# A change to a kernel

A Trainium2 kernel in raw Bass. Each change is traced through the code before it is run; then its result is given, and at the end why.

## The inputs

From the reference program:

~~~python
kernel_name = 'mk_cond_seq_d4_seqx_r8_38a781'
~~~

The reference program's inputs, by name, type and shape:

~~~text
x: float32 [32, 128, 144]
cond_1152: float32 [32, 144]
L0_cond_w_adaln: float32 [144, 864]
L0_cond_b_adaln: float32 [864]
L0_cond_w_qkv: float32 [144, 432]
L0_cond_b_qkv: float32 [432]
L0_cond_w_proj: float32 [144, 144]
L0_cond_b_proj: float32 [144]
L0_cond_w_gate: float32 [144, 4]
L0_cond_w1: float32 [4, 144, 576]
L0_cond_b1: float32 [4, 576]
L0_cond_w2: float32 [4, 576, 144]
L0_cond_b2: float32 [4, 144]
L1_cond_W_qkv: float32 [144, 432]
L1_cond_b_qkv: float32 [432]
L1_cond_W_proj: float32 [144, 144]
L1_cond_b_proj: float32 [144]
L1_cond_W_fc1: float32 [144, 576]
L1_cond_b_fc1: float32 [576]
L1_cond_W_fc2: float32 [576, 144]
L1_cond_b_fc2: float32 [144]
L1_cond_W_ada: float32 [144, 864]
L1_cond_b_ada: float32 [864]
L2_cond_g1: float32 [1]
L2_cond_g2: float32 [1]
L2_cond_qkv_w: float32 [432, 144]
L2_cond_qkv_b: float32 [432]
L2_cond_qg: float32 [1]
L2_cond_kg: float32 [1]
L2_cond_proj_w: float32 [144, 144]
L2_cond_proj_b: float32 [144]
L2_cond_fc1_w: float32 [576, 144]
L2_cond_fc1_b: float32 [576]
L2_cond_fc2_w: float32 [144, 576]
L2_cond_fc2_b: float32 [144]
L2_cond_ada_w: float32 [864, 144]
L2_cond_ada_b: float32 [864]
L3_cond_qkv_w: float32 [144, 432]
L3_cond_qkv_b: float32 [432]
L3_cond_proj_w: float32 [144, 144]
L3_cond_proj_b: float32 [144]
L3_cond_fc1_w: float32 [144, 576]
L3_cond_fc1_b: float32 [576]
L3_cond_fc2_w: float32 [576, 144]
L3_cond_fc2_b: float32 [144]
L3_cond_ada_w: float32 [144, 864]
L3_cond_ada_b: float32 [864]
~~~

## The kernel

This version passes the check below. Parts that the changes do not touch are left out, as marked.

~~~python
import math
from contextlib import ExitStack
from functools import partial
import concourse.bass as bass
from concourse import mybir
F32 = mybir.dt.float32
F32R = mybir.dt.float32r
BF16 = mybir.dt.bfloat16
I32 = mybir.dt.int32
ALU = mybir.AluOpType
ACT = mybir.ActivationFunctionType
AX = mybir.AxisListType
B, T, C = 32, 128, 144
H, D = 16, 9
HID = 576
E = 4
L = 4
G = 4
NG = B // G
TG = G * T
CM = 128
CR_CH = C - CM
REM = 4 * CR_CH + 2
# ... lines 24 to 26 left out
TB = T // H
# ... lines 28 to 31 left out
PAD = 128 - TAIL
VS = D + 1
VW = H * VS + 32
CR = 64
# ... lines 36 to 40 left out
UNITS = 8
AHEAD = 5
# ... lines 43 to 56 left out
def turned_at(l, g):
    return 16 * l + 3 + g if g < 7 else None
# ... lines 59 to 63 left out
def prepared_mlp(l, g):
    m, nxt = 16 * l + 8, 16 * l + 16
# ... lines 66 to 74 stand in the diff
    l, which, g = k // 16, k % 16 // 8, k % 8
# ... lines 76 to 78 left out
def build(nc, io):
    ctx = ExitStack()
    with ctx:
        def sb(name, shape, dt=F32):
            return ctx.enter_context(nc.sbuf_tensor(name, shape, dt))
        def sem(name):
            return ctx.enter_context(nc.semaphore(name))
        X = sb("X", [T, B, C])
        ident = sb("ident", [128, 128])
        maskb = sb("maskb", [TB, 2, T], BF16)
        identb = sb("identb", [128, 128], BF16)
        masks = sb("masks", [128, 2])
        gains = sb("gains", [128, 4])
        g12 = sb("g12", [128, 2])
        mhalf = sb("mhalf", [128, G])
        si = sb("si", [128, B])
        sir = sb("sir", [CR_CH + 1, B])
        wqkv = sb("wqkv", [CM, L, 3 * C])
        wproj = sb("wproj", [CM, L, C])
        wfc1_t = sb("wfc1", [CM, E * HID + PAD])
        wfc1 = wfc1_t[:, 0:E * HID].rearrange("p (e n) -> p e n", e=E)
        wfc2 = sb("wfc2", [128, E, KT, C])
        wgate = sb("wgate", [CM, E])
        rqkv = sb("rqkv", [REM, L, 3 * C], F32R)
        rproj = sb("rproj", [REM, L, C], F32R)
        rfc1_t = sb("rfc1", [REM, E * HID + PAD], F32R)
        rfc1 = rfc1_t[:, 0:E * HID].rearrange("p (e n) -> p e n", e=E)
        rgate = sb("rgate", [REM - 2, E], F32R)
        modm = sb("modm", [CM, L, 4, B])
        modr = sb("modr", [REM - 2, L, 4, B])
# ... lines 109 to 117 left out
        hr = sb("hr", [REM, 3, TG], F32R)
        parts = sb("parts", [QK_ROWS, 3, 3, TG], BF16)
# ... lines 120 to 122 left out
        negm = sb("negm", [T, G, 2, 64], BF16)
        mT = sb("mT", [128, G, T], BF16)
        pick = sb("pick", [128, 8, T], BF16)
        prob = sb("prob", [T, 4, 512])
        V = sb("V", [T, 3, G, VW])
        OT = sb("OT", [128, 2, 4, T])
# ... lines 129 to 133 left out
        onr = sb("onr", [REM, TG], F32R)
# ... lines 135 to 146 left out
        prob_f = prob[:].rearrange("p a n -> p (a n)")
        hid_f = hid[:].rearrange("p k t -> p (k t)")
        def by_token(n):
# ... lines 150 to 167 stand in the diff
        bank = [ctx.enter_context(nc.psum_tensor(f"bank{i}", [128, 512], F32)) for i in range(8)]
        qk_scr = nc.dram_tensor("qk_scr", [2, 2, 3, D, H, TG], BF16, kind="Internal").ap()
# ... lines 170 to 181 stand in the diff
        q_g = [sem("q_g0"), sem("q_g1")]
        s_ada, s_ht, s_hr, s_qk, s_qt = sem("s_ada"), sem("s_ht"), sem("s_hr"), sem("s_qk"), sem("s_qt")
        s_v, s_sm, s_mt, s_st, s_pv = sem("s_v"), sem("s_sm"), sem("s_mt"), sem("s_st"), sem("s_pv")
        s_otok, s_ont, s_onr, s_pj = sem("s_otok"), sem("s_ont"), sem("s_onr"), sem("s_pj")
        s_fc1, s_y, s_lg, s_vt = sem("s_fc1"), sem("s_y"), sem("s_lg"), sem("s_vt")
        a_si, a_gt, a_ht, a_p1, a_qt = sem("a_si"), sem("a_gt"), sem("a_ht"), sem("a_p1"), sem("a_qt")
        a_sq, a_exp, a_v, a_ot, a_ont = sem("a_sq"), sem("a_exp"), sem("a_v"), sem("a_ot"), sem("a_ont")
        a_gelu, a_ha, a_oa, a_vt = sem("a_gelu"), sem("a_ha"), sem("a_oa"), sem("a_vt")
        d_set, d_wa, d_ws, d_mod, d_stat = sem("d_set"), sem("d_wa"), sem("d_ws"), sem("d_mod"), sem("d_stat")
        d_mv, d_hm, d_hr, d_rep = sem("d_mv"), sem("d_hm"), sem("d_hr"), sem("d_rep")
        d_r1, d_sm, d_mt, d_rec = sem("d_r1"), sem("d_sm"), sem("d_mt"), sem("d_rec")
        d_on, d_onr, d_gate, d_ss = sem("d_on"), sem("d_onr"), sem("d_gate"), sem("d_ss")
        d_nw, d_qn, d_top, d_cw, d_y = sem("d_nw"), sem("d_qn"), sem("d_top"), sem("d_cw"), sem("d_y")
# ... lines 195 to 200 stand in the diff
            chunks += [("qkv", l), ("proj", l)]
        NEAR = 2
        EARLY = len(chunks)
# ... lines 204 to 208 left out
        def staged(i):
            return i % NST if i < EARLY else i - EARLY
# ... lines 211 to 219 left out
        y_base = [8 * sum(Y_OF[:l]) for l in range(L + 1)]
        def operand(l, side, n, U, s, i):
# ... lines 222 to 226 left out
            at = (G * c + b) * TG
# ... lines 228 to 273 stand in the diff
                sp.dma_start(wfc1[:, at, :], w1[0:CM, :]).then_inc(done, 16)
                sp.dma_start(wfc2[:, at, 0:KT - 1, :], w2[0:128 * (KT - 1), :].rearrange("(k p) c -> p k c", p=128)) \
# ... lines 276 to 294 stand in the diff
                sp.dma_start(gbuf[:, i1 % 2, :, :].rearrange("t b c -> t (b c)"),
                             gate_scr[l, w, G * g:G * g + G, :].rearrange("b c -> (b c)").unsqueeze(0)
                             .to_broadcast([T, G * C])).then_inc(q_g[i1 % 2], 16)
            def write_parts(l, n):
# ... lines 299 to 302 left out
                for m in range(3):
# ... lines 304 to 306 left out
                    for side in range(2):
# ... lines 308 to 316 left out
                        for part in range(3):
                            sp.dma_start(tok_scr[p, side, :, :, part, a:b].rearrange("c b d h w -> (d h) (c b) w"),
# ... lines 319 to 328 stand in the diff
                    sp.wait_ge(s_v, CR + 2 * 26)
# ... lines 330 to 352 left out
            def masks_in():
                sp.wait_ge(s_st, CR + 16 * 24)
                sp.wait_ge(s_sm, CR + 16 * 24)
                for r in range(3):
                    for s in range(2):
                        for side in range(2):
                            row = 64 * s + KS
                            sp.dma_start(qk[row:row + TB, side, r].rearrange("r h t -> r (h t)")
                                         .rearrange("r (x t) -> r x t", t=T),
                                         maskb[:, side, :].unsqueeze(1).to_broadcast([TB, 8 * G, T])) \
                                .then_inc(q_mask, 16)
# ... lines 364 to 374 stand in the diff
                for g in range(8):
                    if g < 6:
                        write_parts(l, n0 + g + 2)
                        read_parts(l, n0 + g + 2)
# ... lines 379 to 389 stand in the diff
                    masks_in()
                for g in range(8):
# ... lines 392 to 401 left out
                    if l == 3:
# ... lines 403 to 409 stand in the diff
            sp.wait_ge(q_out, 16 * NG)
# ... lines 411 to 437 stand in the diff
                for b in range(G):
                    mm = pe.transpose(bank[o][:, T * b:T * b + T], xn[:, i % 2, b, 0:CM], ident[:])
                mm.then_inc(s_ht, 1)
# ... lines 441 to 450 left out
            def q_and_k(l, n, m, o):
                out = bank[o][0:QK_ROWS, :]
                if l == 2:
                    pe.wait_ge(d_qn, CR + 8 * (n - 16) + (8 if m else 4))
                    qs, _ = by_token(n)
                    for b in range(G):
                        mm = pe.transpose(out[:, T * b:T * b + T], qs[:, b, QK_ROWS * m:QK_ROWS * m + QK_ROWS], ident[:])
                    mm.then_inc(s_qk, 1)
                    return
                k = 16 * l + n % 8
                cols = slice(QK_ROWS * m, QK_ROWS * m + QK_ROWS)
                wait_normed(k)
                h, r = hT[:, slot_of(k), :], hr[:, slot_of(k), :]
                if l == 3:
                    h, r = (x.rearrange("c (b i y z) -> c y b i z", b=G, i=TB, y=4) for x in (h, r))
                pe.matmul(out, wqkv[:, l, cols], h, start=True, stop=False)
                pe.matmul(out, rqkv[:, l, cols], r, start=False, stop=True).then_inc(s_qk, 1)
# ... lines 468 to 497 left out
            def scores_for_max(l, U):
                n = U // UNITS
                pe.wait_ge(d_sm, CR + 2 * U)
                if U % UNITS == 0:
                    for s in range(2):
                        pe.wait_ge(q_r[n % 3][s], fetched(n))
                for i in range(4):
                    for s in range(2):
                        mm = pe.matmul(bank[s][:, T * i:T * i + T], operand(l, 0, n, U, s, i),
                                       operand(l, 1, n, U, s, i), start=True, stop=True)
                        if i == 3:
                            mm.then_inc(s_sm, 1)
# ... lines 510 to 550 left out
            def on_rem(n, o):
                pe.wait_ge(g_ox, CR + n + 1)
                for b in range(G):
# ... lines 554 to 559 stand in the diff
                    out, at = bank[o][:, C * (b % 2):C * (b % 2) + C], slice(T * b, T * b + T)
                    pe.matmul(out, OnT[:, at], wproj[:, l, :], start=True, stop=False)
                    mm = pe.matmul(out, onr[:, at], rproj[:, l, :], start=False, stop=True)
# ... lines 563 to 605 stand in the diff
                    pe.wait_ge(d_hm, CR + 4 * (NTH[m0 + 2] + 1))
                start_layer(l)
                for g in range(8):
                    n, m = n0 + g, m0 + g
                    new = turned_at(l, g)
                    for u in range(UNITS):
                        U = UNITS * n + u
# ... lines 613 to 728 left out
            def mlp(l):
# ... lines 730 to 832 left out
                def after_seq(g, b):
# ... lines 834 to 837 left out
                    if l == 1 and g in (4, 6):
                        n = N + (g - 4) // 2
                        o = 7 - b % 2
                        if b == 0:
                            pe.wait_ge(d_hm, CR + 4 * (NTH[first_of] + 1))
                        elif b == 1:
                            pe.wait_ge(a_ht, CR + 4 * (NTH[first_of] + 1))
# ... lines 845 to 850 stand in the diff
# ... lines 851 to 859 left out
                for g in range(8):
# ... lines 861 to 864 left out
                    for e in range(E if l == 0 else 1):
                        f0 = fc1_base[l] + FC1_OF[l] * g + KT * e
                        for t in range(KT):
                            first(e, f0, h, (t,))
                            if e == 0:
# ... lines 870 to 876 stand in the diff
                            project(l, N - 1, 1, 7)
                if l == 1:
                    pe.wait_ge(d_hm, CR + 4 * (NTH[M + 2] + 1))
# ... lines 880 to 882 left out
                    for b in range(G):
                        if b < 2:
                            pe.wait_ge(d_r1, CR + 3 * (N + 1) + 2 + b)
# ... lines 886 to 895 stand in the diff
        @block.scalar
        def _(act):
            for x in (a_si, a_gt, a_ht, a_p1, a_qt, a_sq, a_exp, a_v, a_ot, a_ont, a_gelu, a_ha, a_oa,
                      a_vt):
                act.sem_inc(x, CR)
# ... lines 901 to 906 stand in the diff
                                   scale=modm[:, l, 2 * w + 1, at:at + 1], bias=modm[:, l, 2 * w, at:at + 1]) \
                        .then_inc(a_ht, 1)
# ... lines 909 to 962 left out
            def out_rem(n, o):
                act.wait_ge(s_onr, CR + n + 1)
                act.wait_ge(d_onr, CR + n)
                act.activation(ohi[:], bank[o][0:REM - 2, :], ACT.Copy).then_inc(a_oa, 1)
# ... lines 967 to 986 stand in the diff
                    n, m = n0 + g, m0 + g
                    new = turned_at(l, g)
                    q0 = 2 if l == 2 else 0
                    for u in range(UNITS):
                        U = UNITS * n + u
# ... lines 992 to 1018 left out
            def mlp(l):
# ... lines 1020 to 1068 left out
                if l == 1:
                    part1(N + 1, 1, 7)
                    part1(N + 1, 2, 6)
# ... lines 1072 to 1093 stand in the diff
                n = WIDTH[what]
                rows = REM - 2 if what == "gate" else REM
                if i < EARLY:
                    dve.wait_ge(q_st[i % NST],
                                sum((16 if chunks[x][0] == "gate" else 32) for x in range(i % NST, i + 1, NST)))
                else:
                    dve.wait_ge(q_late[i - EARLY], 32)
                st = stage[0:rows, staged(i), 0:n]
                out = rgate[:] if what == "gate" else SPLIT[what][:, slot(what, k), :]
                dve.wait_ge(d_ws, CR + (i if i < EARLY else i + 1))
                dve.tensor_copy(wtmp[0:rows, 0:n], st).then_inc(d_wa, 1)
                dve.wait_ge(d_wa, CR + i + 1)
                dve.scalar_tensor_tensor(out, wtmp[0:rows, 0:n].bitcast(F32), masks[0:rows, 1:2], st,
                                         ALU.mult, ALU.add).then_inc(d_ws, 1)
# ... lines 1108 to 1110 left out
            def stats(k, seqs=range(G)):
                i, g = NTH[k], k % 8
                if k >= 8:
                    dve.wait_ge(g_x, CR + 2 * (k - 7))
                dve.wait_ge(d_mv, CR + 4 * i)
                for b in seqs:
                    dve.bn_stats(stat[:, b, :], X[:, G * g + b, :]).then_inc(d_stat, 1)
                if i >= 2:
                    dve.wait_ge(*normal(ORDER[i - 2]))
                for b in seqs:
                    dve.wait_ge(d_stat, CR + 4 * i + b + 1)
                    dve.bn_aggr(mv[:, i % 2, b, :], stat[:, b, :]).then_inc(d_mv, 1)
            def normalise(k):
                i, l, g = NTH[k], k // 16, k % 8
                p = i % 2
                dve.wait_ge(g_rs, CR + i + 1)
                dve.wait_ge(d_mv, CR + 4 * (i + 1))
                dve.wait_ge(s_hr, CR + i - 1)
                dve.wait_ge(s_ht, CR + i - 1)
                for b in range(G):
                    x = X[:, G * g + b, :]
                    if l == 2:
                        dve.tensor_scalar(xn[:, p, b, :], x, rstd[:, p, b:b + 1], None, ALU.mult).then_inc(d_xn, 1)
                    else:
                        dve.tensor_scalar(xn[:, p, b, :], x, mv[:, p, b, 0:1], rstd[:, p, b:b + 1],
                                          ALU.subtract, ALU.mult).then_inc(d_xn, 1)
# ... lines 1137 to 1193 left out
            def head_max(l, U, s):
                n, u = U // UNITS, U % UNITS
                b = u // 2
                dve.wait_ge(s_sm, CR + 2 * U + s + 1)
                if u % 2 == 0 and s == 0:
                    dve.wait_ge(s_mt, CR + U // 2 - 3)
                dve.tensor_reduce(negm[:, b, s, 4 * (u % 2):4 * (u % 2) + 4],
                                  bank[s][:].rearrange("q (h k) -> q h k", k=T),
                                  AX.X, ALU.max, negate=True).then_inc(d_sm, 1)
# ... lines 1203 to 1228 left out
                return bank[o][:, 0:2 * C].rearrange("t (b c) -> t b c", b=2)
# ... lines 1230 to 1255 stand in the diff
                    n, m = n0 + g, m0 + g
                    new = turned_at(l, g)
                    nxt = turned_at(l, g + 1) if g < 6 else 16 * l + 8 + g - 4
                    q0 = 2 if l == 2 else 0
                    for u in range(UNITS):
                        U = UNITS * n + u
# ... lines 1262 to 1324 left out
            def mlp(l):
                m0, N = 16 * l + 8, 8 * l + 8
                def experts(g, e, q):
# ... lines 1328 to 1331 left out
                    for b in (2 * q, 2 * q + 1):
                        y = bank[4 + q][:, C * (b % 2):C * (b % 2) + C]
                        w = cw[:, b, e:e + 1]
                        if e == 0:
                            ins = dve.tensor_scalar(acc[:, b, :], y, w, None, ALU.mult)
                        else:
                            ins = dve.scalar_tensor_tensor(acc[:, b, :], y, w, acc[:, b, :], ALU.mult, ALU.add)
                    ins.then_inc(d_y, 1)
                for g in range(8):
                    i1 = m0 + g
                    if g == 0:
                        normed(4 * N - 1)
# ... lines 1344 to 1370 left out
                    if g == 0:
                        for q in range(2):
                            dve.wait_ge(s_pj, CR + 2 * N - 1 + q)
                            gated(m0 - 1, q, pair_of(6 + q))
                    if l == 0:
                        for e in range(1, E):
# ... lines 1377 to 1382 stand in the diff
                        gated(i1, q, acc[:, 2 * q:2 * q + 2, :] if l == 0 else pair_of(4 + q))
                if l == 1:
                    rest1(N + 1, 1, 7)
# ... lines 1386 to 1432 stand in the diff
            for l in range(1, L):
# ... lines 1434 to 1436 left out
        def _(pool):
            for x in (g_zero, g_set, g_ra, g_rb, g_rc, g_rd, g_rs, g_xn, g_xr, g_p2, g_p3, g_x, g_ew, g_ox):
                pool.sem_inc(x, CR)
            def prepare(k):
                factor(k)
                rows(k)
                copies(k)
# ... lines 1444 to 1479 left out
            def copies(k):
                i = NTH[k]
                p = i % 2
                pool.wait_ge(*normal(k))
                pool.wait_ge(s_hr, CR + i - 1)
                pool.tensor_copy(xr[:, p], xn[:, p, :, CM:C].unsqueeze(2).to_broadcast([T, G, 4, CR_CH])).then_inc(g_xr, 1)
# ... lines 1486 to 1496 left out
            def add_to_x(i1):
                g = i1 % 8
                for q in range(2):
                    pool.wait_ge(d_gate, CR + 2 * i1 + q + 1)
                    x = X[:, G * g + 2 * q:G * g + 2 * q + 2, :]
                    pool.tensor_tensor(x, x, gx[:, q, :, :], ALU.add).then_inc(g_x, 1)
# ... lines 1503 to 1514 stand in the diff
                    prepare(3)
# ... lines 1516 to 1562 left out
# ... lines 1563 to 1569 stand in the diff
class Inputs:
    pass
def kernel(**inputs):
# ... lines 1573 to 1577 left out
    def put(name, a):
        a = np.ascontiguousarray(a)
        arrays["in_" + name] = a
        return nc.dram_tensor("in_" + name, list(a.shape), F32, kind="ExternalInput").ap()
# ... lines 1582 to 1584 left out
    io = Inputs()
    io.x = given("x")
    io.cT = given("cond_1152", turned=True)
    io.ident = put("ident", np.eye(128, dtype=np.float32))
    masks = np.zeros((128, 2), np.float32)
    masks[CR_CH:2 * CR_CH, 0] = masks[3 * CR_CH:4 * CR_CH, 0] = -1.0
    masks[2 * CR_CH:4 * CR_CH, 1] = masks[REM - 1, 1] = -1.0
    io.masks = put("masks", masks)
    own = np.arange(T)[None, :] // 4 % TB == np.arange(TB)[:, None]
    io.block_mask = put("block_mask", np.stack([np.where(own, 0.0, MASK), own], axis=1).astype(np.float32))
    io.gains = [given("L2_cond_" + x) for x in ("g1", "g2", "qg", "kg")]
    ada = [("L0_cond_w_adaln", "L0_cond_b_adaln"), ("L1_cond_W_ada", "L1_cond_b_ada"),
           ("L2_cond_ada_w", "L2_cond_ada_b"), ("L3_cond_ada_w", "L3_cond_ada_b")]
# ... lines 1598 to 1616 left out
    ada, qkv, proj = pairs(ada, 2), qkv_pairs(qkv), pairs(proj, 2)
# ... lines 1618 to 1622 left out
    io.ada_w, io.ada_b = [w for w, _ in ada], [b for _, b in ada]
    io.qkv_w, io.proj_w = [w for w, _ in qkv], [w for w, _ in proj]
    io.gate_w = given("L0_cond_w_gate")
    def rest(what, k):
        if what == "gate":
            return io.gate_w[CM:C, :], None
        w, b = {"qkv": qkv, "proj": proj, "fc1": fc1}[what][k]
        return w[CM:C, :], b
    io.rest = rest
    io.mlp = lambda k: (fc1[k][0], fc2[k][0], fc2[k][1])
    io.out = nc.dram_tensor("out", [B, T, C], F32, kind="ExternalOutput").ap()
# ... lines 1634 to 1636 left out
~~~

## The check

Each version is built for the chip and then run in the instruction-level simulator with its race detector on. The run must end, and the outputs must be finite and agree with the reference within bounds. A version can fail by a data race, a semaphore race, a deadlock, NaN or inf, wrong values, a read of memory that it has not written, or a refusal by the build. The simulator fills memory that was never written with NaN and refuses most reads of bytes that still belong to an earlier tile.

## Change 1, to the kernel above

~~~diff
--- before.py
+++ after.py
@@ -66,9 +66,9 @@
     if l == L - 1:
         return {1: [m + 4], 2: [m + 5], 3: [m + 6], 4: [m + 7]}.get(g, [])
     return {0: [], 1: [m + 4], 2: [nxt], 3: [m + 5], 4: [m + 6, nxt + 1], 5: [m + 7], 6: [nxt + 2], 7: [nxt + 3]}[g]
-BY_POOL = [k for l in range(L) for k in ([0, 1, 2, 3] if l == 0 else []) + [turned_at(l, g) for g in range(1, 7)]
+BY_POOL = [k for l in range(L) for k in ([3] if l == 0 else []) + [turned_at(l, g) for g in range(1, 7)]
            + [16 * l + 10, 16 * l + 11]]
-BY_DVE = [k for l in range(L) for g in range(8) for k in prepared_mlp(l, g)]
+BY_DVE = [0, 1, 2] + [k for l in range(L) for g in range(8) for k in prepared_mlp(l, g)]
 NTH_POOL = {k: i for i, k in enumerate(BY_POOL)}
 NTH_DVE = {k: i for i, k in enumerate(BY_DVE)}
 def slot_of(k):
@@ -150,18 +150,21 @@
             room = prob_f if n < 18 else hid_f
             return (room[:, 0:G * 2 * C].rearrange("t (b n) -> t b n", b=G),
                     room[:, G * 2 * C:(G + 2) * 2 * C].rearrange("t (b n) -> t b n", b=2))
-        maskf = prob_f[0:TB, 0:2 * T].rearrange("p (a t) -> p a t", a=2)
+        wfc2_f = wfc2[:].rearrange("p e k c -> p (e k c)")
+        maskf = wfc2_f[0:TB, L * C:L * C + 2 * T].rearrange("p (a t) -> p a t", a=2)
+        gsb = wfc2_f[0:2 * B, 0:L * C].rearrange("b (l n) -> b l n", l=L)
         vt = [wfc1[0:TOK_V[0], E - 1, 0:TG], wfc2[0:TOK_V[1], E - 1].rearrange("p k c -> p (k c)")[:, 0:TG]]
         rt = wfc2[:, E - 1].rearrange("p k c -> p (k c)")[:, TG:TG + G * 2 * H].rearrange("t (b h) -> t b h", b=G)
         def turned_v(n):
             room = qk[0:G * D, n - 24, 2].rearrange("p h t -> p (h t)").bitcast(F32) if n < 26 else hid_f[0:G * D]
             return room[:, 0:H * T]
-        gsb = parts[0:B].rearrange("p m a t -> p (m a t)").bitcast(F32)[:, 0:L * 2 * C].rearrange("b (l n) -> b l n", l=L)
         qk_f = qk[:].rearrange("p a r h t -> p (a r h t)").bitcast(F32)
-        ada = qk_f[:, 0:L * 6 * C].rearrange("p (l n) -> p l n", l=L)
-        adar = qk_f[0:CR_CH + 1, L * 6 * C:2 * L * 6 * C].rearrange("p (l n) -> p l n", l=L)
-        ada4 = qk_f[:, 2 * L * 6 * C:2 * L * 6 * C + 2 * 2 * 4 * 4 * CR_CH] \
-            .rearrange("p (a k n) -> p a k n", a=4, k=4)
+        at1, at2 = 4 * TG, 16 * TG
+        ada = qk_f[:, at1:at1 + L * 6 * C].rearrange("p (l n) -> p l n", l=L)
+        adar = qk_f[0:CR_CH + 1, at2:at2 + L * 6 * C].rearrange("p (l n) -> p l n", l=L)
+        mods_m = qk_f[0:2 * B, at1 + L * 6 * C:at1 + L * 6 * C + 2 * CM].rearrange("b (s c) -> b s c", s=2)
+        mods_r = qk_f[0:2 * B, at2 + L * 6 * C:at2 + L * 6 * C + 2 * (REM - 2)] \
+            .rearrange("b (s k c) -> b s k c", s=2, c=CR_CH)
         NST = 3
         wtmp = hid_f[0:REM, NST * HID:NST * HID + HID].bitcast(F32R)
         stage = hid_f[0:REM, 0:NST * HID].rearrange("p (s n) -> p s n", s=NST)
@@ -170,12 +173,14 @@
         tok_scr = nc.dram_tensor("tok_scr", [2, 2, 4, G, 3, D, H, 32], BF16, kind="Internal").ap()
         v_scr = nc.dram_tensor("v_scr", [2, 4, G, D, H, 32], F32, kind="Internal").ap()
         gate_scr = nc.dram_tensor("gate_scr", [L, 2, B, C], F32, kind="Internal").ap()
-        q_c, q_x0, q_x1, q_w0 = sem("q_c"), sem("q_x0"), sem("q_x1"), sem("q_w0")
+        q_si, q_id, q_c, q_w0 = sem("q_si"), sem("q_id"), sem("q_c"), sem("q_w0")
+        q_wp = sem("q_wp")
+        q_x, q_x3 = [sem(f"q_x{i}") for i in range(3)], sem("q_x3")
         q_ada = [sem(f"q_ada{l}") for l in range(L)]
         q_w1 = sem("q_w1")
         q_st = [sem(f"q_st{i}") for i in range(NST)]
         q_late, q_w2 = [sem(f"q_late{i}") for i in range(L - 1)], sem("q_w2")
-        q_gs, q_out = sem("q_gs"), sem("q_out")
+        q_gs, q_out = [sem(f"q_gs{l}") for l in range(L)], sem("q_out")
         q_w = sem("q_w")
         q_r = [[sem(f"q_r{r}{s}") for s in range(2)] for r in range(3)]
         q_vw, q_vr, q_mask = sem("q_vw"), sem("q_vr"), sem("q_mask")
@@ -195,6 +200,7 @@
         g_zero, g_set, g_ra, g_rb, g_rc = sem("g_zero"), sem("g_set"), sem("g_ra"), sem("g_rb"), sem("g_rc")
         g_rd, g_rs, g_xn, g_xr, g_p2, g_p3 = sem("g_rd"), sem("g_rs"), sem("g_xn"), sem("g_xr"), sem("g_p2"), sem("g_p3")
         g_x, g_ew, g_ox, d_xn = sem("g_x"), sem("g_ew"), sem("g_ox"), sem("d_xn")
+        s_mod, d_ms = sem("s_mod"), sem("d_ms")
         block = ctx.enter_context(nc.Block())
         chunks = [("qkv", 0), ("proj", 0), ("gate", 0)] + [("fc1", L - 1 + e) for e in range(E)]
         for l in range(1, L):
@@ -228,46 +234,35 @@
             return tile.rearrange("r h t -> r (h t)")[:, at + i:at + TG:4]
         @block.sync
         def _(sp):
-            def load_chunk(i):
+            def load_chunk(i, q=sp):
                 what, k = chunks[i]
                 n = WIDTH[what]
                 done = q_st[i % NST] if i < EARLY else q_late[i - EARLY]
                 if NST <= i < EARLY:
                     sp.wait_ge(d_ws, CR + i - NST + 1)
                 src, bias = io.rest(what, k)
-                sp.dma_start(stage[0:4 * CR_CH, staged(i), 0:n], src.unsqueeze(0).to_broadcast([4, CR_CH, n])) \
+                q.dma_start(stage[0:4 * CR_CH, staged(i), 0:n], src.unsqueeze(0).to_broadcast([4, CR_CH, n])) \
                     .then_inc(done, 16)
                 if bias is not None:
-                    sp.dma_start(stage[4 * CR_CH:REM, staged(i), 0:n], bias.unsqueeze(0).to_broadcast([2, n])) \
+                    q.dma_start(stage[4 * CR_CH:REM, staged(i), 0:n], bias.unsqueeze(0).to_broadcast([2, n])) \
                         .then_inc(done, 16)
-            sp.dma_start(si[:], io.cT[0:CM]).then_inc(q_c, 16)
-            sp.wait_ge(d_set, CR + 1)
-            sp.dma_start(sir[0:CR_CH], io.cT[CM:C]).then_inc(q_c, 16)
-            sp.dma_start(ident[:], io.ident).then_inc(q_c, 16)
-            sp.dma_start(masks[:], io.masks).then_inc(q_c, 16)
-            sp.dma_start(maskf, io.block_mask).then_inc(q_c, 16)
-            for i, a in enumerate(io.gains):
-                sp.dma_start(gains[:, i:i + 1], a.unsqueeze(0).to_broadcast([128, 1])).then_inc(q_c, 16)
-            sp.dma_start(ada[:, 0, :], io.ada_w[0][0:CM, :]).then_inc(q_ada[0], 16)
-            sp.dma_start(adar[0:CR_CH, 0, :], io.ada_w[0][CM:C, :]).then_inc(q_ada[0], 16)
-            sp.dma_start(adar[CR_CH:CR_CH + 1, 0, :], io.ada_b[0].unsqueeze(0)).then_inc(q_ada[0], 16)
-            xv = io.x.rearrange("b t c -> t b c")
-            sp.dma_start(X[:, 0:2 * G, :], xv[:, 0:2 * G, :]).then_inc(q_x0, 16)
-            sp.dma_start(wqkv[:, 0, :], io.qkv_w[0][0:CM, :]).then_inc(q_w0, 16)
-            sp.dma_start(wproj[:, 0, :], io.proj_w[0][0:CM, :]).then_inc(q_w0, 16)
-            for i in range(NEAR):
-                load_chunk(i)
-            for l in range(1, L):
+            def load_ada(l):
                 sp.dma_start(ada[:, l, :], io.ada_w[l][0:CM, :]).then_inc(q_ada[l], 16)
                 sp.dma_start(adar[0:CR_CH, l, :], io.ada_w[l][CM:C, :]).then_inc(q_ada[l], 16)
                 sp.dma_start(adar[CR_CH:CR_CH + 1, l, :], io.ada_b[l].unsqueeze(0)).then_inc(q_ada[l], 16)
-            sp.dma_start(X[:, 2 * G:B, :], xv[:, 2 * G:B, :]).then_inc(q_x1, 16)
-            for l in range(L):
+            def save_gates(l):
                 sp.wait_ge(a_gt, CR + l + 1)
-                sp.dma_start(gate_scr[l].rearrange("w b c -> b w c"), gsb[:, l, :].rearrange("b (w c) -> b w c", w=2)) \
-                    .then_inc(q_gs, 16)
-            for i in range(NEAR, NST + NEAR):
-                load_chunk(i)
+                sp.dma_start(gate_scr[l].rearrange("w b c -> (w b) c"), gsb[:, l, :]).then_inc(q_gs[l], 16)
+            xv = io.x.rearrange("b t c -> t b c")
+            load_ada(0)
+            sp.dma_start(X[:, 0:G, :], xv[:, 0:G, :]).then_inc(q_x[0], 16)
+            load_chunk(0)
+            sp.dma_start(wqkv[:, 0, :], io.qkv_w[0][0:CM, :]).then_inc(q_w0, 16)
+            sp.dma_start(X[:, G:2 * G, :], xv[:, G:2 * G, :]).then_inc(q_x[1], 16)
+            load_ada(1)
+            sp.dma_start(X[:, 2 * G:3 * G, :], xv[:, 2 * G:3 * G, :]).then_inc(q_x[2], 16)
+            load_ada(2)
+            load_ada(3)
             def load_mlp(k, done):
                 w1, w2, b2 = io.mlp(k)
                 at = slot("fc1", k)
@@ -276,19 +271,21 @@
                     .then_inc(done, 16)
                 sp.dma_start(wfc2[0:TAIL, at, KT - 1, :], w2[128 * (KT - 1):HID, :]).then_inc(done, 16)
                 sp.dma_start(wfc2[TAIL:TAIL + 1, at, KT - 1, :], b2.unsqueeze(0)).then_inc(done, 16)
-            def far_weights():
-                for l in range(1, L):
-                    sp.dma_start(wqkv[:, l, :], io.qkv_w[l][0:CM, :]).then_inc(q_w1, 16)
-                    sp.dma_start(wproj[:, l, :], io.proj_w[l][0:CM, :]).then_inc(q_w1, 16)
-                sp.dma_start(wgate[:], io.gate_w[0:CM, :]).then_inc(q_w1, 16)
-                for e in range(E):
-                    load_mlp(L - 1 + e, q_w1)
-            def late_weights():
-                sp.wait_ge(s_y, CR + y_base[1])
-                for i in range(EARLY, len(chunks)):
-                    load_chunk(i)
-                for l in range(1, L):
-                    load_mlp(l - 1, q_w2)
+            def far_weights(g):
+                if g < E:
+                    load_mlp(L - 1 + g, q_w1)
+                if 0 < g < L:
+                    sp.dma_start(wqkv[:, g, :], io.qkv_w[g][0:CM, :]).then_inc(q_w1, 16)
+                    sp.dma_start(wproj[:, g, :], io.proj_w[g][0:CM, :]).then_inc(q_w1, 16)
+                if g == 0:
+                    sp.dma_start(wgate[:], io.gate_w[0:CM, :]).then_inc(q_w1, 16)
+            def late_weights(g):
+                if g == 0:
+                    sp.wait_ge(s_y, CR + y_base[1])
+                    for i in range(EARLY, len(chunks)):
+                        load_chunk(i)
+                if g % 2 and g // 2 < L - 1:
+                    load_mlp(g // 2, q_w2)
             def load_gates(i1):
                 l, w, g = i1 // 16, i1 % 16 // 8, i1 % 8
                 sp.wait_ge(d_gate, CR + 2 * i1 - 2)
@@ -319,10 +316,10 @@
                                          src[:, part].rearrange("r (a w) -> r a w", w=32)).then_inc(q_w, 16)
             def read_parts(l, n):
                 p, r = n % 2, n % 3
-                if n < 3:
+                if 1 <= n < 3:
                     sp.wait_ge(d_mod, CR + L)
-                    sp.wait_ge(s_ada, CR + L)
-                else:
+                    sp.wait_ge(s_mod, CR + L)
+                if n >= 3:
                     sp.wait_ge(s_st, CR + 16 * (n - 2))
                     sp.wait_ge(s_sm, CR + 16 * (n - 2))
                 if n == 26:
@@ -364,11 +361,19 @@
             def attention(l):
                 n0, m0 = 8 * l, 16 * l
                 if l == 0:
-                    sp.wait_ge(q_gs, 16 * L)
+                    write_parts(0, 0)
+                    read_parts(0, 0)
+                    for i in range(L):
+                        save_gates(i)
+                    write_parts(0, 1)
+                    read_parts(0, 1)
+                    sp.wait_ge(q_gs[0], 16)
                     load_gates(0)
-                    for n in range(2):
-                        write_parts(0, n)
-                        read_parts(0, n)
+                    sp.dma_start(X[:, 3 * G:B, :], xv[:, 3 * G:B, :]).then_inc(q_x3, 16)
+                    for i in range(NEAR, NST + NEAR):
+                        load_chunk(i)
+                    for i in range(1, L):
+                        sp.wait_ge(q_gs[i], 16)
                 if l == 2:
                     write_parts(l, n0 + 1)
                     read_parts(l, n0 + 1)
@@ -379,11 +384,13 @@
                         if l == 3:
                             turn_values(n0 + g + 2)
                     load_gates(m0 + g + 1)
+                    if l == 0 and g < 5:
+                        far_weights(g)
                     if l == 0 and 1 <= g <= 4:
                         for i in range(3 + 2 * g, 5 + 2 * g):
                             load_chunk(i)
-                    if l == 1 and g == 0:
-                        late_weights()
+                    if l == 1:
+                        late_weights(g)
             def mlp(l):
                 m0, n = 16 * l + 8, 8 * l + 8
                 if l == 2:
@@ -403,7 +410,6 @@
                         sp.wait_ge(g_x, CR + 2 * (m0 + g + 1))
                         sp.dma_start(io.out.rearrange("b t c -> t b c")[:, G * g:G * g + G, :], X[:, G * g:G * g + G, :]) \
                             .then_inc(q_out, 16)
-            far_weights()
             for l in range(L):
                 attention(l)
                 mlp(l)
@@ -411,27 +417,28 @@
         @block.tensor
         def _(pe):
             for x in (s_ada, s_ht, s_hr, s_qk, s_qt, s_v, s_sm, s_mt, s_st, s_pv, s_otok, s_ont, s_onr, s_pj, s_fc1,
-                      s_y, s_lg, s_vt):
+                      s_y, s_lg, s_vt, s_mod):
                 pe.sem_inc(x, CR)
             def layer_mods(l):
                 pe.wait_ge(q_ada[l], 48)
-                pe.wait_ge(d_rep, CR + l + 1)
-                if l >= 2:
-                    pe.wait_ge(d_mod, CR + l - 1)
-                    pe.wait_ge(a_gt, CR + l - 1)
-                o = 3 * (l % 2)
-                for k, col in enumerate((0, C, 3 * C, 4 * C)):
-                    pe.matmul(bank[o][:, B * k:B * k + B], ada[:, l, col:col + CM], si[:], start=True, stop=False)
-                    pe.matmul(bank[o][:, B * k:B * k + B], adar[:, l, col:col + CM], sir[:], start=False, stop=True)
-                for k in range(4):
-                    out = bank[o + 1][0:REM - 2, B * k:B * k + B]
-                    pe.matmul(out, ada4[:, 2 * (l % 2), k, :], si[:], start=True, stop=False)
-                    pe.matmul(out, ada4[0:CR_CH + 1, 2 * (l % 2) + 1, k, :], sir[:], start=False, stop=True)
-                for k, col in enumerate((2 * C, 5 * C)):
-                    pe.matmul(bank[o + 2][0:B, C * k:C * k + C], si[:], ada[:, l, col:col + C], start=True, stop=False)
-                    mm = pe.matmul(bank[o + 2][0:B, C * k:C * k + C], sir[:], adar[:, l, col:col + C],
-                                   start=False, stop=True)
+                if l:
+                    pe.wait_ge(d_ms, CR + l)
+                    pe.wait_ge(a_gt, CR + l)
+                for w in range(2):
+                    out, cols = bank[7][B * w:B * w + B, 0:3 * C], slice(3 * C * w, 3 * C * w + 3 * C)
+                    pe.matmul(out, si[:], ada[:, l, cols], start=True, stop=False)
+                    mm = pe.matmul(out, sir[:], adar[:, l, cols], start=False, stop=True)
                 mm.then_inc(s_ada, 1)
+            def turn_mods(l):
+                pe.wait_ge(d_ms, CR + l + 1)
+                if l:
+                    pe.wait_ge(d_mod, CR + l)
+                for s in range(2):
+                    pe.transpose(bank[4][:, 2 * B * s:2 * B * s + 2 * B], mods_m[:, s, :], ident[0:2 * B, 0:2 * B])
+                for s in range(2):
+                    mm = pe.transpose(bank[4][0:REM - 2, 2 * B * (s + 2):2 * B * (s + 3)],
+                                      mods_r[:, s].rearrange("b k c -> b (k c)"), ident[0:2 * B, 0:2 * B])
+                mm.then_inc(s_mod, 1)
             def t_main(k, o):
                 i = NTH[k]
                 pe.wait_ge(*normal(k))
@@ -554,6 +561,9 @@
                     mm = pe.transpose(bank[o][0:REM - 2, T * b:T * b + T], Onr[:, b].rearrange("t r c -> t (r c)"), ident[:])
                 mm.then_inc(s_onr, 1)
             def project(l, n, q, o):
+                if n == 0:
+                    pe.wait_ge(q_wp, 16)
+                    pe.wait_ge(d_ws, CR + NEAR)
                 pe.wait_ge(a_ont, CR + n + 1)
                 pe.wait_ge(d_onr, CR + n + 1)
                 for b in (2 * q, 2 * q + 1):
@@ -563,43 +573,50 @@
                 mm.then_inc(s_pj, 1)
             def start_layer(l):
                 U0 = 64 * l
-                if l == 1:
-                    pe.wait_ge(d_top, CR + 2 * 8)
-                if l == 3:
-                    pe.wait_ge(q_mask, 16 * 12)
                 for i in range(AHEAD):
-                    scores_for_max(l, U0 + i)
+                    if l in (0, 2):
+                        scores_for_max(l, U0 + i)
                     if i in (2, 4):
                         turn_max((U0 + i) // 2 - 1)
                 scores(l, U0)
             def attention(l):
                 n0, m0, last = 8 * l, 16 * l, 64 * l + 64
                 if l == 0:
-                    pe.wait_ge(q_w0, 32)
-                    pe.wait_ge(d_ws, CR + NEAR)
-                    pe.wait_ge(d_mod, CR + L)
-                    pe.wait_ge(a_gt, CR + L)
+                    layer_mods(0)
+                    turn_mods(0)
                     t_rem(0, 5)
                     t_main(0, 6)
-                    q_and_k(l, 0, 0, 0)
-                    q_and_k(l, 0, 1, 1)
-                    q_and_k(l, 0, 2, 2)
-                    pe.wait_ge(d_hm, CR + 4)
+                    pe.wait_ge(q_w0, 16)
+                    pe.wait_ge(d_ws, CR + 1)
+                    pe.wait_ge(d_set, CR + 2)
+                    for m in range(3):
+                        q_and_k(l, 0, m, m)
+                    layer_mods(1)
                     t_rem(1, 5)
                     t_main(1, 6)
+                    pe.wait_ge(d_mod, CR + 1)
                     values(l, 0, 0, 3)
                     values(l, 0, 1, 4)
-                    pe.wait_ge(d_r1, CR + 3)
                     for m in range(3):
+                        pe.wait_ge(d_r1, CR + m + 1)
                         q_and_k(l, 1, m, m)
+                    pe.wait_ge(a_v, CR + 2)
+                    turn_mods(1)
+                    layer_mods(2)
                     pe.wait_ge(d_hm, CR + 8)
                     t_rem(2, 5)
+                    pe.wait_ge(a_ht, CR + 8)
                     t_main(2, 6)
-                    pe.wait_ge(a_v, CR + 2)
+                    turn_mods(2)
+                    layer_mods(3)
+                    turn_mods(3)
+                    pe.wait_ge(d_mod, CR + 4)
                     values(l, 1, 0, 3)
                     values(l, 1, 1, 4)
                     pe.wait_ge(d_r1, CR + 6)
                     pe.wait_ge(a_v, CR + 4)
+                    pe.wait_ge(a_gt, CR + L)
+                    pe.wait_ge(d_set, CR + 3)
                 elif l == 2:
                     pe.wait_ge(a_qt, CR + 4 * 3)
                 else:
@@ -845,6 +862,14 @@
                         else:
                             pe.wait_ge(a_qt, CR + 4 * (n - 16) + b - 1)
                         q_and_k_by_token(n, b, o)
+                    if l in (0, 2) and g == 7:
+                        if b == 0 and l == 0:
+                            pe.wait_ge(d_top, CR + 2 * 8)
+                        if b == 0 and l == 2:
+                            pe.wait_ge(q_mask, 16 * 12)
+                        scores_for_max(l + 1, UNITS * N + b)
+                        if b == 3:
+                            scores_for_max(l + 1, UNITS * N + 4)
                     if l == 1 and g in (5, 7) and b == 3:
                         pe.wait_ge(a_ht, CR + 4 * (NTH[M + (g - 3) // 2] + 1))
                         q_and_k(2, N + (g - 5) // 2, 0, 6)
@@ -870,7 +895,7 @@
                                 after_tile(g, t)
                         for b in range(G):
                             second(e, g, f0, b)
-                            if e == 0:
+                            if e == (E - 1 if l == 0 and g == 7 else 0):
                                 after_seq(g, b)
                         if g == 0 and e == 0:
                             project(l, N - 1, 0, 6)
@@ -886,10 +911,8 @@
                         else:
                             pe.wait_ge(a_qt, CR + 4 * (N + 2 - 16) + b - 1)
                         q_and_k_by_token(N + 2, b, 7 - b % 2)
-            pe.wait_ge(q_c, 16 * 9)
             pe.wait_ge(a_si, CR + 2)
-            for l in range(L):
-                layer_mods(l)
+            pe.wait_ge(q_id, 16)
             for l in range(L):
                 attention(l)
                 mlp(l)
@@ -901,6 +924,8 @@
             def mod_main(k, o, seqs=range(G)):
                 l, w, g = k // 16, k % 16 // 8, k % 8
                 act.wait_ge(s_ht, CR + NTH[k] + 1)
+                if k == 0:
+                    act.wait_ge(d_mod, CR + 1)
                 for b in seqs:
                     at = G * g + b
                     act.activation(hT[:, slot_of(k), T * b:T * b + T], bank[o][:, T * b:T * b + T], ACT.Identity,
@@ -967,20 +992,25 @@
             def attention(l):
                 n0, m0, last = 8 * l, 16 * l, 64 * l + 64
                 if l == 0:
+                    gates(0)
                     mod_main(0, 6)
                     round_rem(0)
                     for m in range(3):
                         part1(0, m, m)
+                    gates(1)
                     mod_main(1, 6)
                     round_rem(1)
                     values_out(0, 0, 0, 3)
                     values_out(0, 0, 1, 4)
                     for m in range(3):
                         part1(1, m, m)
+                    gates(2)
                     mod_main(2, 6)
                     round_rem(2)
+                    gates(3)
                     values_out(0, 1, 0, 3)
                     values_out(0, 1, 1, 4)
+                    act.wait_ge(d_mod, CR + L)
                 for s in range(2):
                     weights(l, 64 * l, s)
                 for g in range(8):
@@ -1072,22 +1102,32 @@
                     act.wait_ge(s_y, CR + y_base[2])
                     for b in range(G):
                         head_squares(N + 2, b, 7 - b % 2)
-            act.wait_ge(q_c, 16 * 9)
+            def gates(l):
+                act.wait_ge(s_ada, CR + l + 1)
+                act.activation(gsb[:, l, :], bank[7][0:2 * B, 2 * C:3 * C], ACT.Tanh if l == 2 else ACT.Copy) \
+                    .then_inc(a_gt, 1)
+            act.dma_start(si[:], io.cT[0:CM]).then_inc(q_si, 16)
+            act.dma_start(ident[:], io.ident).then_inc(q_id, 16)
+            act.wait_ge(d_set, CR + 1)
+            act.dma_start(sir[0:CR_CH], io.cT[CM:C]).then_inc(q_si, 16)
+            act.dma_start(masks[:], io.masks).then_inc(q_c, 16)
+            act.wait_ge(q_si, 16 * 2)
             act.activation(si[:], si[:], ACT.Silu).then_inc(a_si, 1)
             act.activation(sir[0:CR_CH], sir[0:CR_CH], ACT.Silu).then_inc(a_si, 1)
-            for l in range(L):
-                act.wait_ge(s_ada, CR + l + 1)
-                act.activation(gsb[:, l, :], bank[3 * (l % 2) + 2][0:B, 0:2 * C], ACT.Tanh if l == 2 else ACT.Copy) \
-                    .then_inc(a_gt, 1)
-            act.wait_ge(d_mod, CR + L)
-            act.wait_ge(q_gs, 16 * L)
+            src, bias = io.rest(*chunks[1])
+            act.dma_start(stage[0:4 * CR_CH, 1, 0:C], src.unsqueeze(0).to_broadcast([4, CR_CH, C])).then_inc(q_st[1], 16)
+            act.dma_start(stage[4 * CR_CH:REM, 1, 0:C], bias.unsqueeze(0).to_broadcast([2, C])).then_inc(q_st[1], 16)
+            act.dma_start(wproj[:, 0, :], io.proj_w[0][0:CM, :]).then_inc(q_wp, 16)
+            act.dma_start(maskf, io.block_mask).then_inc(q_c, 16)
+            for i, a in enumerate(io.gains):
+                act.dma_start(gains[:, i:i + 1], a.unsqueeze(0).to_broadcast([128, 1])).then_inc(q_c, 16)
             for l in range(L):
                 attention(l)
                 mlp(l)
         @block.vector
         def _(dve):
             for x in (d_set, d_wa, d_ws, d_mod, d_stat, d_mv, d_hm, d_hr, d_r1, d_sm, d_mt, d_rec, d_on, d_onr, d_gate,
-                      d_ss, d_nw, d_qn, d_top, d_cw, d_y, d_rep, d_xn):
+                      d_ss, d_nw, d_qn, d_top, d_cw, d_y, d_rep, d_xn, d_ms):
                 dve.sem_inc(x, CR)
             def split_chunk(i):
                 what, k = chunks[i]
@@ -1230,26 +1270,45 @@
             def attention(l):
                 n0, m0, last = 8 * l, 16 * l, 64 * l + 64
                 if l == 0:
+                    dve.wait_ge(q_x[0], 16)
                     stats(0)
+                    mods_out(0)
+                    dve.wait_ge(q_c, 16)
+                    split_chunk(0)
+                    normalise(0)
+                    take_mods(0)
+                    dve.wait_ge(q_x[1], 16)
                     stats(1)
                     mod_rem(0, 5)
                     split_rem(0)
-                    stats(2)
+                    normalise(1)
                     for m in range(3):
                         rest1(0, m, m)
+                    mods_out(1)
                     mod_rem(1, 5)
                     split_rem(1)
+                    dve.wait_ge(q_x[2], 16)
+                    stats(2)
+                    normalise(2)
                     for m in range(3):
                         rest1(1, m, m)
+                    take_mods(1)
+                    mods_out(2)
                     mod_rem(2, 5)
                     split_rem(2)
-                    dve.wait_ge(q_x1, 16)
+                    take_mods(2)
+                    mods_out(3)
+                    set_up()
+                    take_mods(3)
+                    split_chunk(1)
+                    dve.wait_ge(q_x3, 16)
                     stats(3)
                 if l == 1:
                     dve.wait_ge(d_gate, CR + 2 * m0)
                 for U in range(64 * l, 64 * l + AHEAD):
-                    for s in range(2):
-                        head_max(l, U, s)
+                    if l in (0, 2):
+                        for s in range(2):
+                            head_max(l, U, s)
                     if U % 2 == 0 and U > 64 * l:
                         max_out(U // 2 - 1)
                 for g in range(8):
@@ -1377,6 +1436,10 @@
                             for q in range(2):
                                 experts(g, e, q)
                         dve.wait_ge(d_y, CR + Y_OF[0] * (g + 1))
+                    if l in (0, 2) and g == 7:
+                        for U in range(UNITS * N, UNITS * N + AHEAD):
+                            for s in range(2):
+                                head_max(l + 1, U, s)
                     for q in range(2):
                         if l:
                             dve.wait_ge(s_y, CR + y_base[l] + 2 * g + q + 1)
@@ -1386,47 +1449,36 @@
                     rest1(N + 1, 2, 6)
                     head_sums(N + 2)
                     head_factors(N + 2)
-            def replicate(l):
-                dve.wait_ge(q_ada[l], 48)
-                dve.wait_ge(s_ada, CR + l - 1)
-                for a, src in ((0, ada[:, l, :]), (1, adar[:, l, :])):
-                    rows = src.shape[0]
-                    src = src.rearrange("p (w s c) -> p w s c", w=2, s=3)
-                    for w in range(2):
-                        out = ada4[0:rows, 2 * (l % 2) + a, 2 * w:2 * w + 2, :].rearrange("p s (r c) -> p s r c", r=4)
-                        ins = dve.tensor_copy(out, src[:, w, 0:2, CM:C].unsqueeze(2).to_broadcast([rows, 2, 4, CR_CH]))
-                ins.then_inc(d_rep, 1)
+            def mods_out(l):
+                dve.wait_ge(s_ada, CR + l + 1)
+                if l:
+                    dve.wait_ge(s_mod, CR + l)
+                src = bank[7][0:2 * B, 0:2 * C].rearrange("b (s c) -> b s c", s=2)
+                dve.tensor_copy(mods_m, src[:, :, 0:CM])
+                dve.tensor_copy(mods_r, src[:, :, CM:C].unsqueeze(2).to_broadcast([2 * B, 2, 4, CR_CH])).then_inc(d_ms, 1)
             def take_mods(l):
-                o = 3 * (l % 2)
-                dve.wait_ge(s_ada, CR + l + 1)
-                for out, src in ((modm[:, l], bank[o][:, 0:4 * B]), (modr[:, l], bank[o + 1][0:REM - 2, 0:4 * B])):
+                dve.wait_ge(s_mod, CR + l + 1)
+                for out, src in ((modm[:, l], bank[4][:, 0:4 * B]), (modr[:, l], bank[4][0:REM - 2, 4 * B:8 * B])):
                     out = out.rearrange("c (w s) b -> c w s b", s=2)
-                    src = src.rearrange("c (w s b) -> c w s b", s=2, b=B)
+                    src = src.rearrange("c (s w b) -> c w s b", s=2, b=B)
                     dve.tensor_copy(out[:, :, 0, :], src[:, :, 0, :])
                     ins = dve.tensor_scalar(out[:, :, 1, :], src[:, :, 1, :], 1.0, None, ALU.add)
                 ins.then_inc(d_mod, 1)
+            def set_up():
+                dve.tensor_copy(identb[:], ident[:])
+                for r in (0, 64):
+                    dve.tensor_copy(pick[r:r + 64], ident[r:r + 64, r:r + 8].unsqueeze(2).to_broadcast([64, 8, T]))
+                dve.memset(negm[:], 0.0)
+                dve.memset(onr[REM - 2:REM].bitcast(F32), 1.0)
+                dve.memset(wfc1_t[:, E * HID:E * HID + PAD], 0.0)
+                dve.memset(rfc1_t[:, E * HID:E * HID + PAD].bitcast(F32), 0.0)
+                dve.wait_ge(q_c, 16 * 6)
+                dve.tensor_copy(maskb[:], maskf)
+                dve.tensor_scalar(g12[:], gains[:, 0:2], float(C) ** 0.5, None, ALU.mult).then_inc(d_set, 1)
+                dve.wait_ge(d_set, CR + 3)
+            dve.memset(mhalf[:], -0.5)
             dve.memset(sir[:], 1.0).then_inc(d_set, 1)
-            dve.memset(mhalf[:], -0.5)
-            dve.memset(wfc1_t[:, E * HID:E * HID + PAD], 0.0)
-            dve.memset(rfc1_t[:, E * HID:E * HID + PAD].bitcast(F32), 0.0)
-            dve.memset(hr[REM - 2:REM].bitcast(F32), 1.0)
-            dve.memset(onr[REM - 2:REM].bitcast(F32), 1.0)
-            dve.wait_ge(q_c, 16 * 9)
-            dve.tensor_copy(identb[:], ident[:])
-            for r in (0, 64):
-                dve.tensor_copy(pick[r:r + 64], ident[r:r + 64, r:r + 8].unsqueeze(2).to_broadcast([64, 8, T]))
-            dve.memset(negm[:], 0.0)
-            dve.tensor_copy(maskb[:], maskf)
-            dve.tensor_scalar(g12[:], gains[:, 0:2], float(C) ** 0.5, None, ALU.mult).then_inc(d_set, 1)
-            replicate(0)
-            for i in range(NEAR):
-                split_chunk(i)
-            for l in range(L):
-                if l + 1 < L:
-                    replicate(l + 1)
-                take_mods(l)
-            dve.wait_ge(d_mod, CR + L)
-            dve.wait_ge(q_x0, 16)
+            dve.memset(hr[REM - 2:REM].bitcast(F32), 1.0).then_inc(d_set, 1)
             attention(0)
             ones_row(EARLY)
             mlp(0)
@@ -1503,12 +1555,14 @@
             def attention(l):
                 n0, m0 = 8 * l, 16 * l
                 if l == 0:
-                    prepare(0)
-                    prepare(1)
+                    for k in range(2):
+                        factor(k)
+                        copies(k)
                     pool.wait_ge(g_xr, CR + 2)
                     for m in range(3):
                         parts23(0, m)
-                    prepare(2)
+                    factor(2)
+                    copies(2)
                     pool.wait_ge(g_xr, CR + 3)
                     for m in range(3):
                         parts23(1, m)
@@ -1563,7 +1617,7 @@
             ones = V[:].rearrange("t p b v -> t (p b) v")[:, :, 0:H * VS].rearrange("t a (h e) -> t a h e", e=VS)
             pool.memset(ones[:, :, :, D], 1.0).then_inc(g_set, 1)
             pool.wait_ge(g_set, CR + 1)
-            pool.wait_ge(d_set, CR + 2)
+            pool.wait_ge(d_set, CR + 1)
             for l in range(L):
                 attention(l)
                 mlp(l)
~~~

### Trace

1. Hunks in order.
   - `BY_POOL`/`BY_DVE`: k = 0, 1, 2 are normalised by VectorE.
   - Aliases: `gsb` and `maskf` move to `wfc2`; `ada`, `adar`, `mods_m`, `mods_r` sit in `qk`.
   - Semaphores: `q_si`, `q_id`, `q_wp`, `q_x[3]`, `q_x3`, `q_gs[l]`, `s_mod`, `d_ms` are new; `q_c` now counts 6 DMAs.
   - sync: loads are reordered; `far_weights(g)` and `late_weights(g)` are spread over groups; `read_parts` waits change.
   - tensor: `layer_mods` uses bank 7, `turn_mods` bank 4; the layer 0 start is rewoven; `scores_for_max` for layers 1 and 3 moves into `mlp(l)` at g == 7 (banks 0, 1, `d_sm`); `after_seq` runs at e = 3 when l = 0, g = 7.
   - scalar: `gates(l)` reads bank 7; small loads are issued there.
   - vector: `mods_out`, `take_mods`, `set_up`; `head_max` for layers 1 and 3 moves into `mlp` at g == 7.
   - gpsimd: `factor` and `copies` replace `prepare` for k = 0..2; the `d_set` wait drops to 1.

2. Does the `qk` alias collide with `read_parts(0, 0)`, which now has no `d_mod` or `s_ada` wait? One (side, r) block is 8*512 bf16, that is 2048 floats. `ada` covers 2048..5504 and `mods_m` 5504..5760; `adar` covers 8192..11648 and `mods_r` 11648..11776. The r = 0 blocks are 0..2048 and 6144..8192, so they are disjoint. For n = 1, `d_mod >= CR+L` and `s_mod >= CR+L` close the overlap.

3. Are the modulation shapes right? `bank[7][32w:32w+32, 0:432]` takes 1728 bytes, within one bank, at start partitions 0 and 32. The two accumulation groups are in different quadrants, so neither start flag clears the other. The transposes give columns 64s + 32w + b, which is the `"c (s w b)"` read by `take_mods`. `mods_r` flattens to 64 rows, equal to REM-2. These agree.

4. Is bank 7 reused safely? `layer_mods(l)` waits for `d_ms >= CR+l` and `a_gt >= CR+l`. Bank 4: `values(0,0,1,4)` follows `d_mod >= CR+1`, `turn_mods(1)` follows `a_v >= CR+2`, and `values(0,1,1,4)` follows `d_mod >= CR+4`. Writes against reads are ordered. However, `gates(l)` and `mods_out(l)` both wait for `s_ada >= CR+l+1`, with no wait between the two, and read quadrants 0 and 1 of bank 7. The Trainium skill's PSUM page counts ScalarE and VectorE reads of one bank and quadrant as a collision. That is a possible fault; whether the simulator reports two reads is not shown.

5. `far_weights(0)` overwrites `wfc2` bytes holding `gsb` and `maskf`. `gsb` is drained by waits on every `q_gs[i]`. `maskf` is read in `set_up`, followed by `split_chunk(1)`; sync's `load_chunk(4)` waits for `d_ws >= CR+2`, before `far_weights(0)`. Closed.

6. Removed waits. `mod_rem(0, 5)` reads `modr` after `take_mods(0)` with no printed `d_mod` wait, but `stats(1)` stands between them and waits on later VectorE completions through `d_stat`. `ident` reaches VectorE through `s_mod`, since PE waits on `q_id` first. `hr` ones are covered by `d_set >= CR+2`, `onr`, `pick` and `negm` by CR+3. `mhalf` precedes the `sir` memset whose increment gives CR+1.

7. Can `dve.wait_ge(q_c, 16)` be met by another DMA? ScalarE issues `masks` on `q_c`, then later `maskf` and four gains on the same semaphore, with no wait on `q_c` between. The DMA page of the Trainium skill says that completions are not FIFO per issuing engine and each DMA contributes up to 16 separate increments. Increments from `maskf` can therefore help reach 16 before `masks` has landed. Nothing printed closes this; it is a semaphore race that depends on overlap, while the other new partial needs received their own semaphores (`q_gs[l]`, `q_x[i]`).

8. Startup progress. VectorE: `mods_out(0)` needs `s_ada` 1, from PE after `a_si`. `normalise(0)` needs `g_rs` from `factor(0)`, which follows `stats(0)`. `take_mods(0)` needs `turn_mods(0)`, which needs `d_ms` 1. `mod_main(0)` needs `d_mod` 1. For k = 2, `factor(2)` follows `parts23(0, m)`, whose VectorE side `rest1(0, m)` precedes `normalise(2)`. `take_mods(3)` needs `q_c` 96, all issued before ScalarE's `attention(0)`. No cycle appears here.

9. Now the moved scores at l = 0, g = 7. PE runs, for e = 3:
   `second(e, g, f0, b)` then `after_seq(g, b)`, whose body calls `scores_for_max(l + 1, UNITS * N + b)`. With N = 8, U = 64 + b.
   - b = 0: `second` for b = 0, then U = 64 waits for `d_sm >= CR + 128`; units 0..63 supply exactly 128, so it goes.
   - b = 1: `second` for b = 1, then U = 65 waits for `d_sm >= CR + 130`. That needs `head_max(1, 64, 0)` and `head_max(1, 64, 1)`.

10. Where does VectorE perform `head_max(1, 64, s)`? In g = 7 of `mlp(0)` it stands after `for e in range(1, E)` with `experts(g, e, q)` for both q, and after `dve.wait_ge(d_y, CR + Y_OF[0] * (g + 1))`. The last of these, `experts(7, 3, 1)`, reads sequences 2 and 3 from bank 5. Their products come from `second(3, 7, f0, 2)` and `second(3, 7, f0, 3)`, which PE issues only after `after_seq(7, 1)` returns.

11. Could `experts(7, 3, 1)` go early? Its own wait lines are left out. It needs the e = 3 results, and without a wait for them it would be an unordered PSUM read, also a fault. With a proper wait the loop is closed: PE holds at `d_sm >= CR+130`, VectorE holds on the result for b = 2, 3. PE executes its queue in order, so `second` for b = 2 cannot pass the wait. Beyond the base `CR`, no other printed line increments `d_sm`.

12. Does l = 2 have the same cycle? There VectorE's `head_max(3, ...)` stands before the `gated` loop with its `s_y` waits, and there are no extra experts. U = 193 is released by `head_max` of U = 192 while PE is between sequences. That order is live, which shows that only the l = 0 placement behind `experts` is circular.

13. `late_weights(g)` loads `load_mlp(0..2)` at g = 1, 3, 5 and `far_weights` g = 0..3 issues every former DMA, so the totals on `q_w1` and `q_w2` are kept. Waits on those are left out and no verdict rests on them.

14. Weighing: the `q_c` wait of 16 is a possible semaphore race early on, and the shared read of bank 7 a possible conflict. The cycle between PE's `d_sm >= CR+130` and VectorE's `experts(7, 3, 1)` holds on every schedule. The expected result is that the run stops in the last group of layer 0's MLP, with the `q_c` race the main alternative.

Verdict before the run: it deadlocks (chance of passing: 6 in 100).

### Result

The version failed with a semaphore race.

~~~text
SemaphoreRace: DVE (I-22246) waits for semaphore $102 q_c >= 16, which can be met by Activation (I-17915) (incremented it to 16) and also by Activation (I-17926) (incremented it to 96): on hardware the wait may pass after either.
~~~

## Trying a fix

Step 7 found this. The wait for `q_c` >= 16 is VectorE's before `split_chunk(0)`; ScalarE's I-17915 is the `masks` load, and I-17926, reaching 96, is the last of six. `masks` needs its own semaphore, leaving five loads for `set_up`.

~~~diff
--- before.py
+++ after.py
@@ -175,5 +175,5 @@
         gate_scr = nc.dram_tensor("gate_scr", [L, 2, B, C], F32, kind="Internal").ap()
         q_si, q_id, q_c, q_w0 = sem("q_si"), sem("q_id"), sem("q_c"), sem("q_w0")
-        q_wp = sem("q_wp")
+        q_wp, q_masks = sem("q_wp"), sem("q_masks")
         q_x, q_x3 = [sem(f"q_x{i}") for i in range(3)], sem("q_x3")
         q_ada = [sem(f"q_ada{l}") for l in range(L)]
@@ -1111,5 +1111,5 @@
             act.wait_ge(d_set, CR + 1)
             act.dma_start(sir[0:CR_CH], io.cT[CM:C]).then_inc(q_si, 16)
-            act.dma_start(masks[:], io.masks).then_inc(q_c, 16)
+            act.dma_start(masks[:], io.masks).then_inc(q_masks, 16)
             act.wait_ge(q_si, 16 * 2)
             act.activation(si[:], si[:], ACT.Silu).then_inc(a_si, 1)
@@ -1274,5 +1274,5 @@
                     stats(0)
                     mods_out(0)
-                    dve.wait_ge(q_c, 16)
+                    dve.wait_ge(q_masks, 16)
                     split_chunk(0)
                     normalise(0)
@@ -1473,5 +1473,5 @@
                 dve.memset(wfc1_t[:, E * HID:E * HID + PAD], 0.0)
                 dve.memset(rfc1_t[:, E * HID:E * HID + PAD].bitcast(F32), 0.0)
-                dve.wait_ge(q_c, 16 * 6)
+                dve.wait_ge(q_c, 16 * 5)
                 dve.tensor_copy(maskb[:], maskf)
                 dve.tensor_scalar(g12[:], gains[:, 0:2], float(C) ** 0.5, None, ALU.mult).then_inc(d_set, 1)
~~~

`q_masks` reaches 16 only through the `masks` load, and the block mask with four gains gives exactly 80 on `q_c`, so both waits count every increment. The new risk is one more semaphore. A larger risk is the cycle of steps 9 to 11 at `d_sm` in group 7, which this race may have hidden; its decisive waits are partly left out, so the outcome is open. Chance of passing: 45 in 100.

The patched version failed with a data race.

~~~text
PsumBankConflict: PSUM bank conflict (core 0): Activation READ(bank7) and the earlier DVE READ(bank7) both use PSUM bank 7, partitions 0-31, and nothing orders them: the earlier instruction is DVE instruction #13 and engine Activation is only synchronized with DVE instructions through #2. Two engines may not access one 2048-byte PSUM bank within the same 32-partition quadrant at the same time, reads included and whether or not their bytes overlap (here partitions 0-63 on DVE and 0-63 on Activation): the bank is one single-ported RAM per partition and the hardware does not arbitrate. On trn2 the NEFF runs to completion and NRT reports TRAINIUM_NC_ERROR_TYPE_PSUM_COLLISION (NRT_EXEC_COMPLETED_WITH_ERR, code 1004), a colliding read can return corrupted data and a colliding Activation or DVE write is mostly dropped; measured for every pairing of a PE write, an Activation read or write and a DVE read or write in one block, clean across quadrants and across banks. Order the two with a semaphore wait, or put them on different banks. (neuron-cc's scheduler fences such pairs, in a pass concou
~~~

### A second try, on top of the first

The first patch cured its fault; a conflict it hid now shows. Step 4 named it: `gates(l)` on Activation and `mods_out(l)` on DVE both read bank 7, partitions 0-63, after the same `s_ada` count. Activation is synchronized with DVE only through #2, not the read #13. The change gave the two reads one bank. Activation has to wait for `d_ms` at CR + l + 1, which `mods_out(l)` raises at its last read; `layer_mods` waits for both readers anyway. The cycle of steps 9 to 11 is still ahead: PE's unit 65 needs `d_sm` at CR + 130, while VectorE likely waits in `experts(7, 3, 1)` for products issued behind it. Taking the five moved units before that expert opens the cycle.

~~~diff
--- before.py
+++ after.py
@@ -1104,4 +1104,5 @@
                         head_squares(N + 2, b, 7 - b % 2)
             def gates(l):
+                act.wait_ge(d_ms, CR + l + 1)
                 act.wait_ge(s_ada, CR + l + 1)
                 act.activation(gsb[:, l, :], bank[7][0:2 * B, 2 * C:3 * C], ACT.Tanh if l == 2 else ACT.Copy) \
@@ -1434,8 +1435,12 @@
                     if l == 0:
                         for e in range(1, E):
+                            if g == 7 and e == E - 1:
+                                for U in range(UNITS * N, UNITS * N + AHEAD):
+                                    for s in range(2):
+                                        head_max(l + 1, U, s)
                             for q in range(2):
                                 experts(g, e, q)
                         dve.wait_ge(d_y, CR + Y_OF[0] * (g + 1))
-                    if l in (0, 2) and g == 7:
+                    if l == 2 and g == 7:
                         for U in range(UNITS * N, UNITS * N + AHEAD):
                             for s in range(2):
~~~

Each `mods_out(l)` depends only on ScalarE work placed before `gates(l)`, so the new wait adds no cycle and orders both bank 7 reads. In group 7, PE reaches all five units once `experts(7, 2, q)` has freed the banks, and needs nothing from expert 3. The maxima keep their count and order. The left-out waits, and faults that stopped runs have not reached, remain the risk. Chance of passing: 66 in 100.

The patched version passed the check.

The pass confirms both orders: `q_masks` has one load, and `gates(l)` waits for the last read of `mods_out(l)`. The patch cures both reported faults and puts the two bank 7 reads in one fixed order. Its old `s_ada` wait is now redundant. Moving the five units ahead of the last expert was not tested alone, and the cycle it answers was a guess at left-out wait lines. The patched version was not run on a chip.

## Why change 1 failed

The first rule comes from the message and the DMA page: a wait for only part of the total of a semaphore shared by unordered DMAs does not say which of them has landed. Before the change every wait on `q_c` asked for all nine loads, `16 * 9`.

The second rule comes from the second message and the PSUM page: two engines need an order between their accesses to one bank and quadrant, reads included. Before the change the gates were read from bank `3 * (l % 2) + 2` and the modulations from the two banks below it, so the same wait on `s_ada` was enough.

The DMA page says that engine completions of a later DMA can fill the count of an earlier one, observed on trn2. A chip could therefore run `split_chunk(0)`, which reads `masks[0:rows, 1:2]`, before `masks` has fully landed. How often that would happen was not measured.

The trace in hindsight. Step 7 found the first fault, but step 14 ranked it below the deadlock as merely "possible". It was described as a race "that depends on overlap". The check rejects a wait that different increments can meet, whether or not they overlap in the run, and this wait stands in layer 0's start, long before group 7 of `mlp(0)`.

Step 4 found the second fault and left open whether two reads are reported. They are, as soon as nothing orders them.

The deadlock of steps 9 to 11 was never reported. Both failures arose in the startup, and the patched version takes the five units before the last expert, so no run reached the printed order. That order supports the cycle, given a proper wait inside `experts`.

To carry over. When a change adds a wait for only part of a semaphore's DMA total, check whether the other increments on that semaphore are ordered after the wait or after the increments that it counts; one ordered after neither races. When it moves two engines' accesses into one PSUM bank and quadrant, reads included, look for the order between them. Rank such startup races ahead of a deadlock that lies later in the run.
